# A change to a kernel

A Trainium2 kernel in Tile for eight cores. Each change is traced through the code before it is run; then its result is given, and at the end why.

## The inputs

From the reference program:

~~~python
kernel_name = 'mk_conv_preact_d2_conv_nchw384_a4d7be'
~~~

The reference program's inputs, by name, type and shape, before any split over the cores:

~~~text
x: bfloat16 [2, 384, 256, 256]
L0_conv_fft_filter: bfloat16 [384, 8, 5]
L0_conv_w_in: bfloat16 [384, 384]
L0_conv_w_dw: bfloat16 [384, 1, 3, 3]
L0_conv_w_out: bfloat16 [384, 192]
L1_conv_alpha_detail: bfloat16 [1, 384, 1, 1]
~~~

## The kernel

This version passes the check below.

~~~python
from collections import deque
import numpy as np
import ml_dtypes
from concourse import mybir
import concourse.bass as bass
from concourse.libnrt import fabric_of, logical_to_physical_core_id, PhysicalAddress
from concourse.kernels.custom_comms.mesh import tile_mesh_alltoall_device, tile_mesh_allgather_device
BF = mybir.dt.bfloat16
FP = mybir.dt.float32
ACT = mybir.ActivationFunctionType
ALU = mybir.AluOpType
AX = mybir.AxisListType
GR = [list(range(8))]
CH = 578
GD = 36
NCH = 4 * CH
G4 = 17 * 128
GX = 132
def input_shard_spec():
    return {
        "x": (None, None, None, ("core_a", "core_b", "hbm")),
        "L1_conv_alpha_detail": (None, ("core_a", "core_b", "hbm"), None, None),
    }
def _pct(k, n, m, trig="cos"):
    R = (k - 1) / 2.0
    co = np.arange(-(k // 2), k // 2 + 1, dtype=np.float32)
    yy, xx = np.meshgrid(co, co, indexing="ij")
    r = np.sqrt(xx * xx + yy * yy)
    th = np.arctan2(yy, xx)
    rn = r / R
    radial = np.cos(np.pi * n * rn) * (rn <= 1.0 + 1e-06).astype(np.float32)
    ang = np.cos(m * th) if trig == "cos" else np.sin(m * th)
    W = radial * ang
    d = np.abs(W).sum()
    if d > 1e-06:
        W = W / d
    return W.astype(np.float32)
def _px(r, c):
    return r * 16 + c
def _tables():
    t = {}
    B64 = np.zeros((40, 64), np.float32)
    for ky in range(8):
        for kx in range(5):
            w = 1.0 if kx in (0, 4) else 2.0
            for dy in range(8):
                for dx in range(8):
                    B64[ky * 5 + kx, dy * 8 + dx] = w * np.cos(2 * np.pi * (ky * dy + kx * dx) / 8) / 64
    t["b64"] = B64
    selc = np.zeros((64, 64, 128), np.float32)
    for rp in range(8):
        for cp in range(8):
            for cq in range(16):
                for rq in range(8):
                    selc[((rp - rq) % 8) * 8 + (cp - cq) % 8, rp * 8 + cp, _px(rq, cq)] = 1
    pm = np.zeros((128, 2), np.float32)
    pm[np.arange(128), (np.arange(128) % 16) // 8] = 1
    t["pm"] = pm
    t["selc"] = selc
    seld = np.zeros((9, 128, 128), np.float32)
    selh = np.zeros((18, 128, 128), np.float32)
    for ro in range(8):
        for co in range(16):
            o = _px(ro, co)
            for dy in (-1, 0, 1):
                for dx in (-1, 0, 1):
                    tap = (dy + 1) * 3 + dx + 1
                    r, c = ro + dy, co + dx
                    if 0 <= r < 8 and 0 <= c < 16:
                        seld[tap, o, _px(r, c)] = 1
                        continue
                    if r == -1 and 0 <= c < 16:
                        h, st = c, 16
                    elif r == 8 and 0 <= c < 16:
                        h, st = 32 + c, 16
                    elif c == -1 and 0 <= r < 8:
                        h, st = 64 + r, 8
                    elif c == 16 and 0 <= r < 8:
                        h, st = 80 + r, 8
                    else:
                        h, st = {(-1, -1): 96, (-1, 16): 98, (8, -1): 100, (8, 16): 102}[(r, c)], 1
                    selh[tap, o, h] = 1
                    selh[9 + tap, o, h + st] = 1
    t["seld"] = seld
    t["selh"] = selh
    cfg = [(1, 0), (2, 0), (0, 1), (1, 1), (2, 1), (0, 2), (1, 2), (2, 2)]
    def bands(W):
        main = np.zeros((128, 128), np.float32)
        halo = np.zeros((115, 128), np.float32)
        for ro in range(8):
            for co in range(16):
                o = ro * 16 + co
                for dy in range(-2, 3):
                    for dx in range(-2, 3):
                        w = W[dy + 2, dx + 2]
                        if dx * dx + dy * dy > 4:
                            continue
                        r, c = ro + dy, co + dx
                        if 0 <= r < 8 and 0 <= c < 16:
                            main[_px(r, c), o] += w
                            continue
                        if r < 0 or r > 7:
                            if 0 <= c < 16:
                                h = {-2: 0, -1: 16, 8: 64, 9: 80}[r] + c
                            else:
                                h = {(-1, -1): 32, (-1, 16): 33, (8, -1): 96, (8, 16): 97}[(r, c)]
                        else:
                            h = {-2: 34, -1: 42, 16: 98, 17: 106}[c] + r
                        halo[h, o] += w
        return main, halo
    am, ah = bands(_pct(5, 0, 0))
    t["amain"], t["ahalo"] = am, ah
    kcs = np.zeros((8, 128, 256), np.float32)
    khs = np.zeros((8, 115, 256), np.float32)
    eps = np.zeros((8, 1), np.float32)
    for i, (n, m) in enumerate(cfg):
        kcs[i, :, :128], khs[i, :, :128] = bands(_pct(5, n, m, "cos"))
        if m:
            kcs[i, :, 128:], khs[i, :, 128:] = bands(_pct(5, n, m, "sin"))
            eps[i, 0] = 1e-4
    t["kcs"], t["khs"], t["eps"] = kcs, khs, eps
    gm = np.zeros((128, 3, 32), np.float32)
    gmt = np.zeros((32, 3, 128), np.float32)
    for b in range(3):
        for p in range(128):
            gm[p, b, (b * 128 + p) // 12] = 1.0 / 96
            gmt[(b * 128 + p) // 12, b, p] = 1
    t["gm"], t["gmt"] = gm, gmt
    return t
def kernel(tc, ins, outs):
    nc = tc.nc
    x, out = ins["x"], outs[0]
    filt, w_in = ins["L0_conv_fft_filter"], ins["L0_conv_w_in"]
    w_dw, w_out = ins["L0_conv_w_dw"], ins["L0_conv_w_out"]
    alpha = ins["L1_conv_alpha_detail"]
    pid = nc.partition_id()
    fab = fabric_of("TRN2")
    tb = _tables()
    bf = lambda a: np.ascontiguousarray(a).astype(ml_dtypes.bfloat16)
    d_pm = nc.inline_tensor(tb["pm"], "t_pm")
    d_b64 = nc.inline_tensor(tb["b64"], "t_b64")
    d_selc = nc.inline_tensor(bf(tb["selc"]), "t_selc")
    d_seld = nc.inline_tensor(bf(tb["seld"]), "t_seld")
    d_selh = nc.inline_tensor(bf(tb["selh"]), "t_selh")
    d_am = nc.inline_tensor(tb["amain"], "t_am")
    d_ah = nc.inline_tensor(tb["ahalo"], "t_ah")
    d_kcs = nc.inline_tensor(bf(tb["kcs"]), "t_kcs")
    d_khs = nc.inline_tensor(bf(tb["khs"]), "t_khs")
    d_eps = nc.inline_tensor(np.broadcast_to(tb["eps"][:, None, :], (8, 128, 1)).astype(np.float32), "t_eps")
    d_gm = nc.inline_tensor(tb["gm"], "t_gm")
    d_gmt = nc.inline_tensor(tb["gmt"], "t_gmt")
    hot_ = np.zeros((115, 128), np.float32)
    hot_[114] = 1
    d_hot = nc.inline_tensor(hot_, "t_hot")
    d_s4 = nc.inline_tensor(np.repeat(np.eye(4, dtype=np.float32), 32, axis=1), "t_s4")
    d_id = nc.inline_tensor(bf(np.eye(128)), "t_id")
    d_idf = nc.inline_tensor(np.eye(128, dtype=np.float32), "t_idf")
    T_d = [[nc.dram_tensor(f"T_d{b}{h}", [128, 8, 1536], BF) for h in range(2)] for b in range(2)]
    G_d = [[nc.dram_tensor(f"G_d{b}{h}", [128, 8, 768], BF) for h in range(2)] for b in range(2)]
    X_d = [[nc.dram_tensor(f"X_d{b}{h}", [128, 8, 1536], BF) for h in range(2)] for b in range(2)]
    dma = nc.sync.dma_start
    evn = [0]
    def evict(o, i, w=None):
        evn[0] += 1
        if (evn[0] & 1 if w is None else w):
            nc.scalar.copy(o, i)
        else:
            nc.vector.tensor_copy(o, i)
    with tc.sbuf_pool(name="cst", bufs=1) as cst, tc.psum_pool(name="ps", bufs=4) as pp, tc.manual_schedule():
        def ps(dt=FP):
            if dt is FP:
                return pp.tile([128, 2, 512], FP, name="ps", tag="ps")
            return pp.tile([128, 2, 1024], BF, name="psb", tag="ps")
        ident = cst.tile([128, 128], BF, name="ident")
        ones = cst.tile([128, 128], FP, name="ones")
        epst = cst.tile([128, 1], FP, name="epst")
        sc1 = [cst.tile([128, 3, 2], FP, name=f"sc1_{b}") for b in range(2)]
        Xn = [cst.tile([128, 2 * GX + G4], BF, name=f"Xn{i}") for i in range(2)]
        H2 = [cst.tile([115, G4], BF, name=f"H2{i}") for i in range(2)]
        KM = [cst.tile([128, 384], BF, name=f"KM{i}") for i in range(2)]
        KH = [cst.tile([115, 384], BF, name=f"KH{i}") for i in range(2)]
        am = cst.tile([128, 128], FP, name="am")
        ah = cst.tile([115, 128], FP, name="ah")
        hot = cst.tile([115, 128], FP, name="hot")
        idf = cst.tile([128, 128], FP, name="idf")
        epsd = cst.tile([128, 1], FP, name="epsd")
        alb = cst.tile([4, 12], BF, name="alb")
        al4 = cst.tile([4, 12], FP, name="al4")
        sel4 = cst.tile([4, 128], FP, name="sel4")
        al = cst.tile([128, 12], FP, name="al")
        def xload(t, b, q, n, eng=nc.sync):
            eng.dma_start(out=t, in_=x[b, :, q * n:(q + 1) * n, :].rearrange("(k c) h w -> c k (h w)", c=128))
        class GN1:
            def __init__(self, b, pool, n, tag, bufs, eng):
                self.eng = eng
                self.b, self.pool, self.n, self.tag, self.bufs = b, pool, n, tag, bufs
                self.nj = n * 32 // 512
                self.st = pool.tile([128, 3, 16, 6], FP, name="st", tag="st", bufs=1)
            def load(self, q):
                t = self.pool.tile([128, 3, self.n * 32], BF, name="xs", tag=self.tag, bufs=self.bufs)
                xload(t[:], self.b, q, self.n, self.eng)
                return t
            def step(self, q, t):
                for k in range(3):
                    for j in range(self.nj):
                        nc.vector.bn_stats(out=self.st[:, k, q * self.nj + j, :], in_=t[:, k, j * 512:(j + 1) * 512])
            def gather(self):
                pool, st = self.pool, self.st
                mv = pool.tile([128, 3, 2], FP, name="mv", tag="mv", bufs=1)
                for k in range(3):
                    nc.vector.bn_aggr(out=mv[:, k, :], in_=st[:, k])
                sq = pool.tile([128, 3, 1], FP, name="sq", tag="sq", bufs=1)
                nc.vector.tensor_tensor(sq[:], mv[:, :, 0:1], mv[:, :, 0:1], ALU.mult)
                nc.vector.tensor_tensor(mv[:, :, 1:2], mv[:, :, 1:2], sq[:], ALU.add)
                self.every = pool.tile([128, 8, 6], FP, name="every", tag="every", bufs=1)
                tile_mesh_allgather_device(tc, self.every[:], mv[:].rearrange("p a b -> p (a b)"), "R p f -> S p R f", replica_groups=GR, stream="a")
            def finish(self):
                pool = self.pool
                tot = pool.tile([128, 6], FP, name="tot", tag="tot", bufs=1)
                nc.vector.tensor_reduce(tot[:], self.every[:].rearrange("p r f -> p f r"), AX.X, ALU.add)
                pt = ps()
                for k in range(3):
                    nc.tensor.matmul(pt[0:32, 0, 0:2], lhsT=gm[:, k, :], rhs=tot[:, 2 * k:2 * k + 2], start=(k == 0), stop=(k == 2))
                gs_ = pool.tile([32, 2], FP, name="gs_", tag="gs_", bufs=1)
                nc.vector.tensor_copy(gs_[:], pt[0:32, 0, 0:2])
                g2 = pool.tile([32, 2], FP, name="g2", tag="g2", bufs=1)
                nc.vector.tensor_tensor(g2[:, 0:1], gs_[:, 0:1], gs_[:, 0:1], ALU.mult)
                nc.vector.tensor_tensor(g2[:, 0:1], gs_[:, 1:2], g2[:, 0:1], ALU.subtract)
                nc.scalar.activation(g2[:, 1:2], g2[:, 0:1], ACT.Sqrt, bias=epst[0:32, :])
                nc.vector.reciprocal(gs_[:, 1:2], g2[:, 1:2])
                pt = ps()
                for k in range(3):
                    nc.tensor.matmul(pt[:, 0, 2 * k:2 * k + 2], lhsT=gmt[:, k, :], rhs=gs_[:], start=True, stop=True)
                nc.vector.tensor_copy(sc1[self.b][:].rearrange("p a b -> p (a b)"), pt[:, 0, 0:6])
        class L1:
            def __init__(self, lp, kp, nland):
                self.lp = lp
                self.xb = deque((Xn[i], H2[i]) for i in range(2))
                self.xi = {}
                self.look = 1
                self.done = 0
                self.land = [kp.tile([128, 7, 1024], BF, name=f"land{i}") for i in range(nland)]
                self.nl = 0
                self.grp = {}
                self.pend = []
            def load(self, g):
                Xc = self.lp.tile([128, 2, 16, 3, 64], BF, name="Xc", tag="Xc", bufs=1)
                for hf in range(2):
                    dma(out=Xc[:, hf].rearrange("p (r k) c f -> p r (k c f)", k=2), in_=X_d[g // 4][hf][:, :, (g % 4) * 384:(g % 4 + 1) * 384])
                self.grp[g] = [Xc]
            def bn(self, g, part):
                Xc = self.grp[g][0]
                if part == 0:
                    self.st = self.lp.tile([128, 12, 6], FP, name="st1", tag="st1")
                fl = Xc[:].rearrange("p h r e f -> p (h r e f)")
                for j in range(part * 3, part * 3 + 3):
                    nc.vector.bn_stats(out=self.st[:, j, :], in_=fl[:, j * 512:(j + 1) * 512])
            def stat(self, g):
                lp = self.lp
                n = g % 2
                st = self.st
                mv = lp.tile([128, 2], FP, name="mv1", tag="mv1")
                nc.vector.bn_aggr(out=mv[:], in_=st[:])
                sq = lp.tile([128, 4], FP, name="sq1", tag="sq1")
                nc.vector.tensor_tensor(sq[:, 0:1], mv[:, 0:1], mv[:, 0:1], ALU.mult)
                nc.vector.tensor_tensor(mv[:, 1:2], mv[:, 1:2], sq[:, 0:1], ALU.add)
                pt = ps()
                nc.tensor.matmul(pt[:, 0, 0:2], lhsT=ones[:], rhs=mv[:], start=True, stop=True)
                nc.vector.tensor_copy(mv[:], pt[:, 0, 0:2])
                nc.vector.tensor_tensor(sq[:, 0:1], mv[:, 0:1], mv[:, 0:1], ALU.mult)
                nc.vector.tensor_tensor(sq[:, 0:1], mv[:, 1:2], sq[:, 0:1], ALU.subtract)
                nc.scalar.activation(sq[:, 1:2], sq[:, 0:1], ACT.Sqrt, bias=epst[:])
                nc.vector.reciprocal(sq[:, 2:3], sq[:, 1:2])
                nc.vector.tensor_scalar(sq[:, 3:4], sq[:, 1:2], -1.0, None, ALU.add)
                nc.vector.scalar_tensor_tensor(KM[n][:, 0:128], idf[:], sq[:, 3:4], am[:], ALU.mult, ALU.add)
                nc.vector.scalar_tensor_tensor(KH[n][:, 0:128], hot[:], mv[0:115, 0:1], ah[:], ALU.mult, ALU.add)
                self.grp[g] += [mv, sq]
            def norm(self, i):
                g, e = divmod(i, 3)
                Xc, mv, sq = self.grp[g]
                X, H = self.xi[i] = self.xb.popleft()
                xv = X[:, GX:GX + G4].rearrange("p (r c f) -> p r c f", c=4, f=32)
                for hf in range(2):
                    nc.vector.tensor_scalar(xv[:, 0:16, :, hf * 16:hf * 16 + 16], Xc[:, hf, :, e].rearrange("p r (c f) -> p r c f", c=4),
                                            mv[:, 0:1], sq[:, 2:3], ALU.subtract, ALU.mult)
                for h0, h1, src, sh in ((0, 32, X[96:128], -1), (32, 33, X[127:128], -129), (33, 34, X[112:113], 127),
                                        (64, 96, X[0:32], 1), (96, 97, X[15:16], -127), (97, 98, X[0:1], 129),
                                        (34, 42, X[14:128:16], -128), (42, 50, X[15:128:16], -128),
                                        (98, 106, X[0:128:16], 128), (106, 114, X[1:128:16], 128)):
                    dma(out=H[h0:h1, :], in_=src[:, GX + sh:GX + sh + G4])
            def mask(self, i):
                H = self.xi[i][1]
                hm = H[:].rearrange("p (a f) -> p a f", f=32)
                nc.vector.memset(hm[0:34, :, 0:1], 0.0)
                nc.vector.memset(hm[64:98, :, 31:32], 0.0)
            def outs(self):
                for f in self.pend:
                    f()
                self.pend = []
            def rnd(self, i, aux):
                b, lp = i // 12, self.lp
                n = (i // 3) % 2
                ri = i % 12
                bufs = self.xi.pop(i)
                self.xb.append(bufs)
                X = bufs[0][:, GX:GX + G4].rearrange("p (r f) -> p r f", f=128)
                Hh = bufs[1][:].rearrange("p (r f) -> p r f", f=128)
                ot = lp.tile([128, 8, 16, 16], BF, name="ot", tag="ot")
                def front(pc):
                    pt = ps()
                    for u in range(2):
                        nc.tensor.matmul(pt[:, u, 0:384], lhsT=X[:, pc + u, :], rhs=KM[n][:], start=True, stop=False)
                        nc.tensor.matmul(pt[:, u, 0:384], lhsT=Hh[:, pc + u, :], rhs=KH[n][:], start=False, stop=True)
                    sq = lp.tile([128, 2, 256], BF, name="sqr", tag="sqr")
                    nc.scalar.activation(sq[:], pt[:, :, 128:384], ACT.Square)
                    dt = lp.tile([128, 2, 128], BF, name="det", tag="det")
                    nc.vector.tensor_tensor(dt[:], sq[:, :, 0:128], sq[:, :, 128:256], ALU.add)
                    return pt, dt, pc
                def back(pt, dt, pc):
                    nc.scalar.activation(dt[:], dt[:], ACT.Sqrt, bias=epsd[:])
                    for u in range(2):
                        nc.vector.scalar_tensor_tensor(ot[:, :, pc + u, :], dt[:, u].rearrange("p (r c) -> p r c", c=16), al[:, ri:ri + 1],
                                                       pt[:, u, 0:128].rearrange("p (r c) -> p r c", c=16), ALU.mult, ALU.add)
                prev = None
                for pc in range(0, 16, 2):
                    cur = front(pc)
                    if aux:
                        aux.pop(0)()
                    if prev:
                        back(*prev)
                    prev = cur
                    if pc < 14:
                        yield
                back(*prev)
                for f in aux:
                    f()
                if i + 1 < 24:
                    self.mask(i + 1)
                for h in range(2):
                    ld = self.land[self.nl % len(self.land)]
                    self.nl += 1
                    src = ot[:, h * 4:h * 4 + 4].rearrange("p r a c -> p (r a c)")
                    with tc.collective(replica_groups=GR, shared_outs=[ld[:]], sems=1, stream=f"g{self.nl % 2}", alternate_barrier_sems=True) as cc:
                        for arm in tc.SwitchCoreId([mybir.EngineType.Pool], n=128):
                            rank = arm.logical % 8
                            if rank == 0:
                                cc.wait_entry_barrier(synchronizes=[ld[:]])
                                cc.wait_inc(cc.sems[0], INC_TOTAL, acquire=[ld[:]])
                                continue
                            l0 = arm.logical - rank
                            dphys = logical_to_physical_core_id(l0, arm.node_id_4)
                            pa0 = PhysicalAddress.from_phys(dphys, node_id=arm.node_id_4) if isinstance(dphys, int) else dphys
                            mask = fab.reachable_engines(arm.pa.rid, arm.pa.pnc // 2, pa0.rid, pa0.pnc // 2)
                            cc.remote_dma(ld[:, rank - 1, :], src, remote_sem=cc.sems[0], pid=pa0.pnc, routing_id=pa0.rid, dma_engine_mask=mask)
                    ov = out[b].rearrange("(s k) (p r) w -> s k p (r w)", k=48, r=8)[1:8, 4 * ri:4 * ri + 4, :, h * 1024:(h + 1) * 1024]
                    self.pend.append(lambda ov=ov, ld=ld: nc.gpsimd.dma_start(out=ov.rearrange("s k p f -> (k p) s f"), in_=ld[:], cond=(pid == 0)))
                self.outs()
                self.pend.append(lambda: nc.gpsimd.dma_start(out=out[b, 4 * ri:4 * ri + 4].rearrange("c (p r) w -> (c p) (r w)", r=8), in_=ot[:].rearrange("p r a c -> p (r a c)"), cond=(pid == 0)))
                self.outs()
                yield
            def addx(self, pool):
                X = pool.tile([128, 2 * GX + G4], BF, name="Xn2")
                H = pool.tile([115, G4], BF, name="H22")
                nc.gpsimd.memset(X[:], 0.0)
                nc.gpsimd.memset(H[:], 1.0)
                self.xb.appendleft((X, H))
                self.look = 2
            def prep(self, upto):
                tasks = []
                while self.done <= min(upto, 23):
                    j = self.done
                    g = j // 3
                    if j % 3 == 0:
                        tasks += [lambda p=p, g=g: self.bn(g, p) for p in range(4)]
                        tasks.append(lambda g=g: self.stat(g))
                    tasks.append(lambda j=j: self.norm(j))
                    if j % 3 == 2 and g < 7 and g != 3:
                        tasks.append(lambda g=g: self.load(g + 1))
                    self.done += 1
                return tasks
            def steps(self):
                self.load(0)
                yield
                for t in self.prep(0):
                    t()
                    yield
                self.mask(0)
                for i in range(24):
                    aux = self.prep(i + self.look)
                    if i == 9:
                        aux.append(lambda: self.load(4))
                    yield from self.rnd(i, aux)
        with tc.sbuf_pool(name="l0w", bufs=1) as wp:
            winT = wp.tile([128, 3, 384], BF, name="winT")
            woutT = wp.tile([96, 2, 384], BF, name="woutT")
            Wm = wp.tile([128, 48, 128], BF, name="Wm")
            WH = wp.tile([128, 48, 128], BF, name="WH")
            WE = wp.tile([128, 48, 96], BF, name="WE")
            gm = wp.tile([128, 3, 32], FP, name="gm")
            gmt = wp.tile([32, 3, 128], FP, name="gmt")
            Es = [wp.tile([128, 2 * GD + NCH], BF, name=f"Eb{i}") for i in range(2)]
            Hb = [wp.tile([128, NCH], BF, name=f"Hb{i}") for i in range(2)]
            with tc.sbuf_pool(name="prep", bufs=1) as pr, tc.sbuf_pool(name="gnp", bufs=3) as gp:
                gn = GN1(0, gp, 32, "xs", 3, nc.sync)
                xs = [gn.load(q) for q in range(3)]
                nc.vector.memset(epst[:], 1e-5)
                nc.vector.memset(ones[:], 1.0 / 128)
                nat = pr.tile([48, 128], BF, name="nat")
                nc.vector.memset(nat[:], 0.0)
                dma2 = nc.scalar.dma_start
                dma2(out=ident[:], in_=d_id[:])
                for h in range(2):
                    sl = slice(24 * h, 24 * h + 24)
                    ch = bass.ds(pid * 24 + 192 * h, 24)
                    dma2(out=nat[sl, 0:40], in_=filt[ch, :, :].rearrange("a k l -> a (k l)"))
                    dma2(out=nat[sl, 96:105], in_=w_dw[ch, :, :, :].rearrange("a o k l -> a (o k l)"))
                    dma2(out=nat[sl, 64 + 9 * h:73 + 9 * h], in_=w_dw[ch, :, :, :].rearrange("a o k l -> a (o k l)"))
                b64 = pr.tile([40, 64], FP, name="b64")
                dma2(out=b64[:], in_=d_b64[:])
                selt = pr.tile([128, 128, 128], BF, name="selt")
                selc, selh, seld = selt[0:64, 0:64], selt[64:82], selt[96:105]
                pm = pr.tile([128, 2], FP, name="pm")
                wn = pr.tile([128, 3, 384], BF, name="wn")
                wo = pr.tile([128, 3, 192], BF, name="wo")
                dma2(out=pm[:], in_=d_pm[:])
                dma3 = nc.gpsimd.dma_start
                dma3(out=selc, in_=d_selc[:])
                dma3(out=wn[:], in_=w_in[:, :].rearrange("(k c) d -> c k d", c=128))
                dma3(out=seld, in_=d_seld[:])
                dma3(out=wo[:], in_=w_out[:, :].rearrange("(k c) d -> c k d", c=128))
                dma3(out=selh, in_=d_selh[:])
                dma3(out=gm[:], in_=d_gm[:])
                dma3(out=gmt[:], in_=d_gmt[:])
                nc.gpsimd.memset(WE[:], 0.0)
                pb = ps(BF)
                nc.tensor.transpose(pb[:, 0, 0:48], nat[:], ident[0:48, 0:48])
                FT = pr.tile([40, 48], FP, name="FT")
                wtap = pr.tile([128, 48], BF, name="wtap")
                w18, w9 = wtap[64:82], wtap[96:105]
                nc.scalar.copy(FT[:], pb[0:40, 0, 0:48])
                nc.scalar.copy(w18, pb[64:82, 0, 0:48])
                nc.scalar.copy(w9, pb[96:105, 0, 0:48])
                pt = ps()
                nc.tensor.matmul(pt[0:64, 0, 0:48], lhsT=b64[:], rhs=FT[:], start=True, stop=True)
                hh = pr.tile([64, 48], BF, name="hh")
                nc.scalar.copy(hh[:], pt[0:64, 0, 0:48])
                wo2 = pr.tile([128, 3, 2, 96], BF, name="wo2")
                for k in range(3):
                    nc.scalar.copy(wo2[:, k].rearrange("p c (r i) -> p c r i", i=12), wo[:, k, :].rearrange("p (r c i) -> p c r i", c=2, i=12))
                for k in range(3):
                    pb = ps(BF)
                    for j in range(3):
                        nc.tensor.transpose(pb[:, 0, j * 128:(j + 1) * 128], wn[:, j, k * 128:(k + 1) * 128], ident[:])
                    wv = winT[:, k, :].rearrange("p (s a i) -> p s a i", a=2, i=4)
                    for a in range(2):
                        nc.scalar.copy(wv[:, :, a, :], pb[:, 0, a * 192:(a + 1) * 192].rearrange("p (s i) -> p s i", i=4))
                for k in range(3):
                    pb = ps(BF)
                    for cc in range(2):
                        nc.tensor.transpose(pb[0:96, 0, cc * 128:(cc + 1) * 128], wo2[:, k, cc, :], ident[:])
                    nc.scalar.copy(woutT[:, :, k * 128:(k + 1) * 128], pb[0:96, 0, 0:256].rearrange("p (c o) -> p c o", c=2))
                Csb = pr.tile([128, 48, 128], BF, name="Csb")
                Dsb = pr.tile([128, 48, 128], BF, name="Dsb")
                def table(sel, rhs, dst):
                    for g in range(8):
                        pt = ps()
                        for q in range(16):
                            nc.tensor.matmul(pt[:, q // 8, (q % 8) * 48:(q % 8) * 48 + 48], lhsT=sel[:, g * 16 + q, :], rhs=rhs, start=True, stop=True)
                        nc.scalar.copy(dst[:, :, g * 16:g * 16 + 16].rearrange("p c (h o) -> p h o c", h=2),
                                       pt[:, :, 0:384].rearrange("p h (o c) -> p h o c", c=48))
                for g in range(4):
                    pt = ps()
                    for q in range(16):
                        nc.tensor.matmul(pt[:, q // 8, (q % 8) * 48:(q % 8) * 48 + 48], lhsT=selc[:, g * 16 + q, :], rhs=hh[:], start=True, stop=True)
                    for k in range(2):
                        for r2 in range(2):
                            o = (g * 2 + r2) * 16 + k * 8
                            iv = pt[:, r2, 0:384].rearrange("p (o c) -> p o c", c=48)
                            ov = Csb[:, :, o:o + 8].rearrange("p c o -> p o c")
                            nc.scalar.mul(ov, iv, pm[:, k:k + 1])
                table(seld, w9, Dsb)
                for h in range(2):
                    cs = slice(24 * h, 24 * h + 24)
                    nc.gpsimd.tensor_copy(WE[:, cs, 16 * h:16 * h + 16], Csb[:, cs, 112:128])
                    nc.gpsimd.tensor_copy(WE[:, cs, 32 + 16 * h:48 + 16 * h], Csb[:, cs, 0:16])
                    nc.gpsimd.tensor_copy(WE[:, cs, 64 + 8 * h:72 + 8 * h], Csb[:, cs, 15:128:16])
                    nc.gpsimd.tensor_copy(WE[:, cs, 80 + 8 * h:88 + 8 * h], Csb[:, cs, 0:128:16])
                for g in range(6):
                    pt = ps()
                    for q in range(8):
                        j = g * 8 + q
                        nc.tensor.matmul(pt[:, q // 4, (q % 4) * 128:(q % 4) * 128 + 128], lhsT=Csb[:, j, :], rhs=Dsb[:, j, :], start=True, stop=True)
                    nc.scalar.copy(Wm[:, g * 8:(g + 1) * 8, :].rearrange("p (a c) o -> p a (c o)", a=2), pt[:])
                for q in range(8):
                    if q + 3 < 8:
                        xs.append(gn.load(q + 3))
                    gn.step(q, xs[q])
                table(selh, w18, WH)
                for i in range(2):
                    nc.gpsimd.memset(Hb[i][:], 0.0)
                    nc.gpsimd.memset(Es[i][:], 0.0)
                gn.gather()
                gn.finish()
                for o, i_ in ((am, d_am), (ah, d_ah), (hot, d_hot), (idf, d_idf), (sel4, d_s4)):
                    dma3(out=o[:], in_=i_[:])
                dma3(out=epsd[:], in_=d_eps[bass.ds(pid, 1), :, :].rearrange("a p f -> (a p) f"))
                dma3(out=alb[:], in_=alpha[:, :, :, :].rearrange("a (g c) h w -> c (a h w g)", c=4))
                for i in range(2):
                    dma3(out=KM[i][:, 128:384], in_=d_kcs[bass.ds(pid, 1), :, :].rearrange("a p f -> (a p) f"))
                    dma3(out=KH[i][:, 128:384], in_=d_khs[bass.ds(pid, 1), :, :].rearrange("a p f -> (a p) f"))
                    nc.gpsimd.memset(Xn[i][:], 0.0)
                    nc.gpsimd.memset(H2[i][:], 1.0)
            class L0:
                uid = 0
                def __init__(self, b, lp, ngt, nt, nxc, nbig, hq):
                    self.hq = hq
                    self.b, self.lp, self.ngt, self.nt, self.nxc, self.nbig = b, lp, ngt, nt, nxc, nbig
                def a2a(self, dst, src):
                    tile_mesh_alltoall_device(tc, dst[:], src[:], "R p S f -> S p R f", replica_groups=GR, stream="a")
                def phase(self, f):
                    L0.uid += 1
                    with tc.sbuf_pool(name=f"ph{L0.uid}", bufs=2) as self.sp:
                        yield from f()
                def xc_load(self, q):
                    xc = self.sp.tile([128, 3, 512], BF, name="xc", tag="xc", bufs=self.nxc)
                    xload(xc[:], self.b, q, 16)
                    return xc
                def in_conv(self):
                    b, lp = self.b, self.lp
                    xcs = [self.xc_load(q) for q in range(self.nxc)]
                    def relay(q):
                        xc = xcs[q]
                        xr = self.sp.tile([128, 3, 2, 256], BF, name="xr", tag="xr", bufs=3)
                        for blk in range(3):
                            nc.vector.tensor_scalar(xr[:, blk].rearrange("p k (h c) -> p k h c", c=16),
                                                    xc[:, blk].rearrange("p (h k w) -> p k h w", k=2, w=16),
                                                    sc1[b][:, blk, 0:1], sc1[b][:, blk, 1:2], ALU.subtract, ALU.mult)
                        if q + self.nxc < 16:
                            xcs.append(self.xc_load(q + self.nxc))
                        return xr
                    nxt = relay(0)
                    for q in range(16):
                        hf, q8 = divmod(q, 8)
                        if q8 == 0:
                            tl = lp.tile([128, 8, 1536], BF, name="tl", tag="big", bufs=self.nbig)
                            tlv = tl[:].rearrange("p s (j f) -> p (s j) f", f=32)
                        xr = nxt
                        for k in range(2):
                            pt = ps()
                            for u in range(2):
                                for blk in range(3):
                                    nc.tensor.matmul(pt[:, u, 0:384], lhsT=xr[:, blk, k, u * 128:u * 128 + 128], rhs=winT[:, blk, :], start=(blk == 0), stop=(blk == 2))
                            if k == 0 and q < 15:
                                nxt = relay(q + 1)
                            f0 = k * 16 + q8 * 2
                            evict(tlv[:, :, f0:f0 + 2].rearrange("p j f -> p f j"), pt[:, :, 0:384])
                            if k == 0:
                                yield 1.2
                        if q8 == 7:
                            self.a2a(T_d[b][hf], tl)
                        yield 1.2
                def tload(self, s):
                    T = self.sp.tile([128, 2, 8, 8, 32], BF, name="T", tag="T", bufs=self.nt)
                    for hf in range(2):
                        dma(out=T[:, hf].rearrange("p r a f -> p r (a f)"), in_=T_d[self.b][hf][:, :, s * 256:(s + 1) * 256])
                    return T
                def estage(self, s, T):
                    H, Eb = Hb[s % 2], Es[s % 2]
                    for i in range(4):
                        if i == 2:
                            yield 1.1
                        pt = ps()
                        for ab in range(2):
                            nc.tensor.matmul(pt[0:96, 0, :], lhsT=WE[:, ab * 24 + s * 4 + i, :], rhs=T[:, :, :, ab * 4 + i, :], start=(ab == 0), stop=(ab == 1))
                        ov = Eb[0:96, GD + i * CH:GD + (i + 1) * CH].rearrange("p (c f) -> p c f", f=34)[:, 0:16, 0:32].rearrange("p c (h f) -> p h c f", h=2)
                        iv = pt[0:96, 0, :].rearrange("p (h c f) -> p h c f", h=2, c=16)
                        if i % 2:
                            nc.vector.tensor_copy(ov, iv)
                        else:
                            nc.scalar.copy(ov, iv)
                    for h0, h1, src, sh in ((0, 32, Eb[0:32], -1), (32, 64, Eb[32:64], 1), (64, 80, Eb[64:80], -34), (80, 96, Eb[80:96], 34),
                                            (96, 98, Eb[15:32:16], -35), (98, 100, Eb[0:17:16], 33),
                                            (100, 102, Eb[47:64:16], -33), (102, 104, Eb[32:49:16], 35)):
                        self.hq.dma_start(out=H[h0:h1, :], in_=src[:, GD + sh:GD + sh + NCH])
                    yield 1.1
                def zstage(self, s, T, gt):
                    lp = self.lp
                    Hv = Hb[s % 2][:].rearrange("p (a c f) -> p a c f", a=4, f=34)
                    for i in range(4):
                        pt = ps()
                        hv = Hv[:, i, 0:16, 0:32].rearrange("p c (h f) -> p h c f", h=2)
                        for ab in range(2):
                            j = ab * 24 + s * 4 + i
                            nc.tensor.matmul(pt[:, ab, :], lhsT=Wm[:, j, :], rhs=T[:, :, :, ab * 4 + i, :], start=True, stop=False)
                            nc.tensor.matmul(pt[:, ab, :], lhsT=WH[:, j, :], rhs=hv, start=False, stop=True)
                        ga = self.sp.tile([128, 512], BF, name="ga", tag="ga")
                        nc.scalar.activation(ga[:], pt[:, 0, :], ACT.Gelu)
                        ci = (s % 3) * 4 + i
                        ov = gt[:].rearrange("p d (h c f) -> p c h d f", h=2, c=12)[:, ci]
                        nc.vector.tensor_tensor(ov, pt[:, 1, :].rearrange("p (h d f) -> p h d f", h=2, d=8),
                                                ga[:].rearrange("p (h d f) -> p h d f", h=2, d=8), ALU.mult)
                        yield 1.1
                def spec(self):
                    Ts = {i: self.tload(i) for i in range(self.nt)}
                    yield from self.estage(0, Ts[0])
                    for s in range(6):
                        if s < 5:
                            yield from self.estage(s + 1, Ts[s + 1])
                        if s % 3 == 0:
                            gt = self.lp.tile([128, 8, 768], BF, name="gt", tag="gt", bufs=self.ngt)
                        yield from self.zstage(s, Ts.pop(s), gt)
                        if s + self.nt < 6:
                            Ts[s + self.nt] = self.tload(s + self.nt)
                        if s % 3 == 2:
                            self.a2a(G_d[self.b][s // 3], gt)
                def out_conv(self):
                    b, lp = self.b, self.lp
                    xcs = [self.xc_load(q) for q in range(self.nxc)]
                    gsd = {}
                    def gload(hf):
                        gsd[hf] = gs = lp.tile([128, 2, 96, 32], BF, name="gs", tag="gt", bufs=self.ngt)
                        for cc in range(2):
                            dma(out=gs[:, cc].rearrange("p (r c) f -> p r (c f)", c=12), in_=G_d[b][cc][:, :, hf * 384:(hf + 1) * 384])
                    def relay(q):
                        hf, q8 = divmod(q, 8)
                        if q8 == 0 and hf not in gsd:
                            gload(hf)
                        gs = gsd[hf]
                        xc = xcs[q]
                        xr = self.sp.tile([128, 3, 2, 256], BF, name="xr", tag="xr", bufs=3)
                        for blk in range(3):
                            nc.vector.tensor_copy(xr[:, blk].rearrange("p k (h c) -> p k h c", c=16),
                                                  xc[:, blk].rearrange("p (h k w) -> p k h w", k=2, w=16))
                        if q + self.nxc < 16:
                            xcs.append(self.xc_load(q + self.nxc))
                        gc = self.sp.tile([128, 4, 2, 96], BF, name="gc", tag="gc")
                        for k in range(2):
                            f0 = k * 16 + q8 * 2
                            nc.vector.tensor_copy(gc[:, k * 2:k * 2 + 2].rearrange("p u a c -> p u (a c)"),
                                                  gs[:].rearrange("p a c f -> p f (a c)")[:, f0:f0 + 2])
                        if q8 == 0 and hf == 0 and self.ngt > 1:
                            gload(1)
                        return xr, gc
                    def turn(q, gc):
                        pb = ps(BF)
                        for v in range(4):
                            for cc in range(2):
                                nc.tensor.transpose(pb[0:96, 0, (v * 2 + cc) * 128:(v * 2 + cc + 1) * 128], gc[:, v, cc, :], ident[:])
                        gT = self.sp.tile([96, 8, 128], BF, name="gT", tag="gT")
                        evict(gT[:].rearrange("p a b -> p (a b)"), pb[0:96, 0, :], 1)
                        return gT
                    rl = [relay(0), relay(1)]
                    gTs = [turn(0, rl[0][1])]
                    for q in range(16):
                        hf, q8 = divmod(q, 8)
                        if q8 == 0:
                            xl = lp.tile([128, 8, 1536], BF, name="xl", tag="big", bufs=self.nbig)
                            xlv = xl[:].rearrange("p s (g k c f) -> p (s g) k c f", g=4, k=2, c=12)
                        xr, gT = rl[q][0], gTs[q]
                        if q < 15:
                            gTs.append(turn(q + 1, rl[q + 1][1]))
                        if q < 14:
                            rl.append(relay(q + 2))
                        yield .8
                        for k in range(2):
                            pt = ps()
                            for u in range(2):
                                for blk in range(3):
                                    nc.tensor.matmul(pt[:, u, blk * 128:(blk + 1) * 128], lhsT=xr[:, blk, k, u * 128:u * 128 + 128], rhs=ident[:], start=(blk == 0), stop=False)
                                for cc in range(2):
                                    nc.tensor.matmul(pt[:, u, 0:384], lhsT=gT[:, (k * 2 + u) * 2 + cc, :], rhs=woutT[:, cc, :], start=False, stop=(cc == 1))
                            for u in range(2):
                                evict(xlv[:, :, k, :, q8 * 2 + u], pt[:, u, 0:384].rearrange("p (s c) -> p s c", c=12), u)
                            if k == 0:
                                yield .9
                        if q8 == 7:
                            self.a2a(X_d[b][hf], xl)
                        yield .9
            with tc.sbuf_pool(name="l0a", bufs=2) as lp:
                l0 = L0(0, lp, 2, 3, 4, 2, nc.sync)
                gn = GN1(1, lp, 16, "xs", 2, nc.gpsimd)
                xs = []
                for n, _ in enumerate(l0.phase(l0.in_conv)):
                    if n >= 29:
                        if len(xs) < 2:
                            xs.append(gn.load(len(xs)))
                q = 0
                for n, _ in enumerate(l0.phase(l0.spec)):
                    if n % 2 == 1 and q < 16:
                        gn.step(q, xs[q])
                        q += 1
                        if len(xs) < 16:
                            xs.append(gn.load(len(xs)))
                for n, _ in enumerate(l0.phase(l0.out_conv)):
                    if n == 4:
                        gn.gather()
                    elif n == 30:
                        gn.finish()
                nc.vector.tensor_copy(al4[:], alb[:])
                pt = ps()
                nc.tensor.matmul(pt[:, 0, 0:12], lhsT=sel4[:], rhs=al4[:], start=True, stop=True)
                nc.vector.tensor_copy(al[:], pt[:, 0, 0:12])
            with tc.sbuf_pool(name="l1", bufs=2) as lp1, tc.sbuf_pool(name="l1k", bufs=1) as kp:
                l1 = L1(lp1, kp, 2)
                B = l1.steps()
                with tc.sbuf_pool(name="l0b", bufs=2) as lp:
                    l0 = L0(1, lp, 1, 2, 3, 1, nc.sync)
                    state = [0.0, 0]
                    rate = 9 * 8 / 135.0
                    def run(gen):
                        for c in gen:
                            state[0] += c
                            while state[1] < (state[0] - 18) * rate:
                                next(B)
                                state[1] += 1
                    def gap(n):
                        for _ in range(n):
                            next(B)
                    run(l0.phase(l0.in_conv))
                    gap(8)
                    run(l0.phase(l0.spec))
                    gap(8)
                    run(l0.phase(l0.out_conv))
                with tc.sbuf_pool(name="l1x", bufs=1) as xp:
                    l1.land += [xp.tile([128, 7, 1024], BF, name=f"landx{i}") for i in range(3)]
                    l1.addx(xp)
                    for _ in B:
                        pass
INC_TOTAL = 3 * 16 + 4 * 8
~~~

## The check

Each version is built for the chip and then run in the instruction-level simulator with its race detector on. The run must end, and the outputs must be finite and agree with the reference within bounds. A version can fail by a data race, a semaphore race, a deadlock, NaN or inf, wrong values, a read of memory that it has not written, or a refusal by the build. The simulator fills memory that was never written with NaN and refuses most reads of bytes that still belong to an earlier tile. Tile gives a tile its slot at its first write; tiles of one tag take their slots in the order in which the code first writes them, while other ready work may be reordered; a deadlock over slots is found when the kernel is built.

## Change 1, to the kernel above

~~~diff
--- before.py
+++ after.py
@@ -326,6 +326,8 @@
                     cur = front(pc)
                     if aux:
                         aux.pop(0)()
+                    if pc in (0, 4, 8) and self.pend:
+                        self.pend.pop(0)()
                     if prev:
                         back(*prev)
                     prev = cur
@@ -354,15 +356,14 @@
                             cc.remote_dma(ld[:, rank - 1, :], src, remote_sem=cc.sems[0], pid=pa0.pnc, routing_id=pa0.rid, dma_engine_mask=mask)
                     ov = out[b].rearrange("(s k) (p r) w -> s k p (r w)", k=48, r=8)[1:8, 4 * ri:4 * ri + 4, :, h * 1024:(h + 1) * 1024]
                     self.pend.append(lambda ov=ov, ld=ld: nc.gpsimd.dma_start(out=ov.rearrange("s k p f -> (k p) s f"), in_=ld[:], cond=(pid == 0)))
-                self.outs()
                 self.pend.append(lambda: nc.gpsimd.dma_start(out=out[b, 4 * ri:4 * ri + 4].rearrange("c (p r) w -> (c p) (r w)", r=8), in_=ot[:].rearrange("p r a c -> p (r a c)"), cond=(pid == 0)))
-                self.outs()
                 yield
             def addx(self, pool):
                 X = pool.tile([128, 2 * GX + G4], BF, name="Xn2")
                 H = pool.tile([115, G4], BF, name="H22")
-                nc.gpsimd.memset(X[:], 0.0)
-                nc.gpsimd.memset(H[:], 1.0)
+                nc.vector.memset(X[:, 0:GX], 0.0)
+                nc.vector.memset(X[:, GX + 16 * 128:], 0.0)
+                nc.vector.memset(H[96:115, :], 1.0)
                 self.xb.appendleft((X, H))
                 self.look = 2
             def prep(self, upto):
@@ -390,6 +391,7 @@
                     if i == 9:
                         aux.append(lambda: self.load(4))
                     yield from self.rnd(i, aux)
+                self.outs()
         with tc.sbuf_pool(name="l0w", bufs=1) as wp:
             winT = wp.tile([128, 3, 384], BF, name="winT")
             woutT = wp.tile([96, 2, 384], BF, name="woutT")
@@ -399,7 +401,7 @@
             gm = wp.tile([128, 3, 32], FP, name="gm")
             gmt = wp.tile([32, 3, 128], FP, name="gmt")
             Es = [wp.tile([128, 2 * GD + NCH], BF, name=f"Eb{i}") for i in range(2)]
-            Hb = [wp.tile([128, NCH], BF, name=f"Hb{i}") for i in range(2)]
+            Hb = [wp.tile([128, NCH], BF, name=f"Hb{i}") for i in range(3)]
             with tc.sbuf_pool(name="prep", bufs=1) as pr, tc.sbuf_pool(name="gnp", bufs=3) as gp:
                 gn = GN1(0, gp, 32, "xs", 3, nc.sync)
                 xs = [gn.load(q) for q in range(3)]
@@ -496,9 +498,8 @@
                         xs.append(gn.load(q + 3))
                     gn.step(q, xs[q])
                 table(selh, w18, WH)
-                for i in range(2):
-                    nc.gpsimd.memset(Hb[i][:], 0.0)
-                    nc.gpsimd.memset(Es[i][:], 0.0)
+                for t in Es + Hb:
+                    nc.gpsimd.memset(t[:], 0.0)
                 gn.gather()
                 gn.finish()
                 for o, i_ in ((am, d_am), (ah, d_ah), (hot, d_hot), (idf, d_idf), (sel4, d_s4)):
@@ -565,7 +566,7 @@
                         dma(out=T[:, hf].rearrange("p r a f -> p r (a f)"), in_=T_d[self.b][hf][:, :, s * 256:(s + 1) * 256])
                     return T
                 def estage(self, s, T):
-                    H, Eb = Hb[s % 2], Es[s % 2]
+                    H, Eb = Hb[s % 3], Es[s % 2]
                     for i in range(4):
                         if i == 2:
                             yield 1.1
@@ -585,7 +586,7 @@
                     yield 1.1
                 def zstage(self, s, T, gt):
                     lp = self.lp
-                    Hv = Hb[s % 2][:].rearrange("p (a c f) -> p a c f", a=4, f=34)
+                    Hv = Hb[s % 3][:].rearrange("p (a c f) -> p a c f", a=4, f=34)
                     for i in range(4):
                         pt = ps()
                         hv = Hv[:, i, 0:16, 0:32].rearrange("p c (h f) -> p h c f", h=2)
@@ -603,9 +604,10 @@
                 def spec(self):
                     Ts = {i: self.tload(i) for i in range(self.nt)}
                     yield from self.estage(0, Ts[0])
+                    yield from self.estage(1, Ts[1])
                     for s in range(6):
-                        if s < 5:
-                            yield from self.estage(s + 1, Ts[s + 1])
+                        if s < 4:
+                            yield from self.estage(s + 2, Ts[s + 2])
                         if s % 3 == 0:
                             gt = self.lp.tile([128, 8, 768], BF, name="gt", tag="gt", bufs=self.ngt)
                         yield from self.zstage(s, Ts.pop(s), gt)
@@ -677,7 +679,7 @@
                             self.a2a(X_d[b][hf], xl)
                         yield .9
             with tc.sbuf_pool(name="l0a", bufs=2) as lp:
-                l0 = L0(0, lp, 2, 3, 4, 2, nc.sync)
+                l0 = L0(0, lp, 2, 4, 4, 2, nc.sync)
                 gn = GN1(1, lp, 16, "xs", 2, nc.gpsimd)
                 xs = []
                 for n, _ in enumerate(l0.phase(l0.in_conv)):
@@ -704,7 +706,7 @@
                 l1 = L1(lp1, kp, 2)
                 B = l1.steps()
                 with tc.sbuf_pool(name="l0b", bufs=2) as lp:
-                    l0 = L0(1, lp, 1, 2, 3, 1, nc.sync)
+                    l0 = L0(1, lp, 1, 4, 3, 1, nc.sync)
                     state = [0.0, 0]
                     rate = 9 * 8 / 135.0
                     def run(gen):
~~~

### Trace

1. The hunks, in the diff's order.
- `rnd`: at `pc in (0, 4, 8)` one entry of `self.pend` is popped and issued. Touches the Pool queue, `land` and `ot`.
- `rnd` tail: both `self.outs()` calls go, so three output DMAs per round are carried into the next round.
- `addx`: two whole-tile Pool memsets become three Vector memsets: `X[:, 0:GX]`, `X[:, GX + 16 * 128:]`, `H[96:115, :]`.
- `steps`: a final `self.outs()`.
- `Hb`: 2 to 3 buffers; the memset loop becomes `for t in Es + Hb`.
- `estage`, `zstage`: `Hb[s % 2]` becomes `Hb[s % 3]`.
- `spec`: `estage` runs two ahead.
- `L0(0, ...)`: `nt` 3 to 4. `L0(1, ...)`: `nt` 2 to 4 (tag `T`).

2. Deferred outputs. Each round appends `ov` for h=0, `ov` for h=1, then the `ot` DMA. The next round pops at pc 0, 4 and 8: exactly three. Does a late closure see a changed `b`, `ri` or `ot`? Each call of `rnd` is its own generator frame, and `ov` and `ld` are bound as defaults, so the values stay. Could `ot` lose its slot? Tag `ot` has two slots. `ot(i)` is last read by the pop at pc 8 of round i+1, and `ot(i+2)` is first written in round i+2. No cycle.

3. Landing buffers. With two `land` tiles, round i+1 reuses land of round i only in its `for h in range(2)` block, after pc 14, so the pops at pc 0 and 4 come first in code order. At the switch to five, the pending reads of the last round are likewise issued before the next collective. Each `ld` read also stays behind its own `cc.wait_inc(cc.sems[0], INC_TOTAL, acquire=[ld[:]])` on Pool. The last round's three are issued by `self.outs()` in `steps`, while pool `l1x` is open, because `for _ in B` exhausts the generator. Nothing here changes a semaphore count.

4. `spec` by hand. `Ts` holds 0 to 3. `estage(0)` and `estage(1)` run. s=0: `estage(2, Ts[2])`, `zstage(0)`, `tload(4)`. s=1: `estage(3, Ts[3])`, `zstage(1)`, `tload(5)`. s=2: `estage(4, Ts[4])`, loaded at s=0. s=3: `estage(5)`. s=4 and 5 run only `zstage`. No missing key. With four slots, `tload(4)` takes the slot of T0, whose readers are `estage(0)` and `zstage(0)`, both already written in code.

5. `Hb` rotation. At s=1 `estage(3)` rewrites `Hb[0]`, after `zstage(0)` read it; `Hb[1]` and `Hb[2]` hold stages 1 and 2. `Es[s % 2]` at `estage(2)` is rewritten after the halo DMAs of `estage(0)` were issued; that write-after-read is on one tracked tile. Rows 104 to 127 of the third `Hb` get zeros from the new loop before `zstage`. Closed.

6. Yield counts. Six `estage` calls give 12 yields and six `zstage` calls give 24, so 36 as before; odd n occurs 18 times, covering 16 `gn.step` calls. For the second batch the costs sum to 38.4 + 39.6 + 41.6 = 119.6; (119.6 − 18) × 72/135 = 54.2, so 55 steps, plus 16 from `gap`: 71. `steps` spends 7 before round 0, leaving 64, which is eight rounds. So `addx` comes at the boundary before round 8, and `load(4)` at i=9 still follows `X_d[1]`.

7. Space, at the fullest point (`l0b` with `spec`), with 32-byte padding.
- `cst`: `Xn` 2 × 4896, `H2` 2 × 4352, `KM` and `KH` 3072, the rest 3616: 25184.
- `l0w`: 2304 + 1536 + 12288 + 12288 + 9216 + 384 + 1536 + 9536 + 3 × 4640 = 63008.
- `l1`: 12288 + 576 + 64 + 64 + 8192 + 2048 + 1024 = 24256. `l1k`: 28672.
- `l0b`: 24576 + 12288 = 36864. Phase: `T` 4 × 8192 + `ga` 2048 = 34816.
- Total 212800. The Trainium skill's page on SBUF gives 224 KiB less 16 KiB of descriptor scratch, about 208 KiB. It fits, narrowly. `l0a` needs about 204000. Closed, narrowly.

8. `addx`, tile `X`. Width 2 × 132 + 2176 = 2440. The memsets cover 0 to 131 and 2180 to 2439. `norm` writes `xv[:, 0:16, :, ...]` with both `hf` halves, so 132 to 2179. All columns are covered before the halo DMAs read `GX + sh` ranges. Closed.

9. `addx`, tile `H`. `nc.vector.memset(H[96:115, :], 1.0)` covers rows 96 to 114, including the ones row 114 that `hot` uses. Who writes 0 to 95? The DMAs of `norm` list (0,32), (32,33), (33,34), (34,42), (42,50), (64,96), (96,97), (97,98), (98,106), (106,114). Rows 50 to 63 are in none of them. `mask` writes rows 0:34 and 64:98 only. The deleted `nc.gpsimd.memset(H[:], 1.0)` was the only writer of rows 50 to 63.

10. Are those rows read? `Hh = bufs[1][:]` spans 115 partitions, and `lhsT=Hh[:, pc + u, :]` with `rhs=KH[n][:]` contracts over all of them. `bands` never uses rows 50 to 63 (`{-2: 34, -1: 42}` plus r ends at 49), so the weights there are zero. That does not remove the read, and zero times NaN is NaN.

11. What do those bytes hold? `H22` belongs to pool `l1x`, opened after `l0b` closes at offset 141120. If pools stack, three `landx` of 14336 and `Xn2` of 4896 put it at 189024 to 193376, which lay within slots of `T` (177984 to 210752), 128-partition tiles from `spec`. The bytes then still belong to an earlier tile, which the simulator refuses. `self.xb.appendleft((X, H))` makes this pair the next one `norm` takes, so a front matmul soon after round 8 reads it.

12. Ranking. The deferred DMAs and the deeper `spec` pipeline close, and space fits narrowly. The partial memset of `H22` leaves rows 50 to 63 without a writer on every schedule, and the first matmul on that tile reads them. Forecast: refusal for a read of bytes still holding an earlier tile's data; NaN is the less likely shape.

Verdict before the run: it reads memory that it has not written, or goes out of bounds (chance of passing: 4 in 100).

### Result

The version read memory that it had not written, or went out of bounds.

~~~text
concourse.bass_interp.WorkerFailure: Worker process crashed during simulation: 1 (exit code 1), 2 (exit code 1), 3 (exit code 1), 4 (exit code 1), 5 (exit code 1), 6 (exit code 1), 7 (exit code 1), 8 (exit code 1)
Worker 1 raised RuntimeError: Attempt to read data for sbuf tensor H22_7304 (id: 513) accessed memory that's potentially conflicting with
- xr_6845 (line 632, id: 498)
(The other workers' errors are in this exception's `raised`, and on stderr.)
~~~

## Trying a fix

Step 9 found it: rows 50 to 63 of `H22` have no writer. `H22_7304` is that tile; `xr_6845`, not the `T` that step 11 named, is the earlier tenant, its slots at 187200 to 196416 covering 189024 to 193376. Those rows need one finite write.

~~~diff
--- before.py
+++ after.py
@@ -364,4 +364,5 @@
                 nc.vector.memset(X[:, 0:GX], 0.0)
                 nc.vector.memset(X[:, GX + 16 * 128:], 0.0)
+                nc.vector.memset(H[32:64, :], 1.0)
                 nc.vector.memset(H[96:115, :], 1.0)
                 self.xb.appendleft((X, H))
~~~

The memset writes rows 32 to 63, so with the halo DMAs and rows 96 to 114 every row of `H22` has a writer before the matmul. The DMAs overwrite rows 32 to 49 later, in tracked order. No tile or semaphore count is added and space is unchanged. The remaining risk is a fault later in the run, such as in the deferred outputs after round 8, which the crash could have hidden; it looks small. Chance of passing: 88 in 100.

The patched version passed the check.

The pass confirms that unwritten rows 50 to 63 were the fault, and it shows no further one behind it in the check; the patched version was not run on a chip. The patch cures the fault and keeps every part of the change. The memset also covers rows 32 to 49, which the halo DMAs of `norm` write anyway. The deferred outputs and the deeper `spec` pipeline passed together, and neither was tested alone.

## Why change 1 failed

The rule is the checker's: most reads of bytes that still belong to an earlier tile are refused, this matmul's among them, and a zero weight does not remove the read. Before the change `nc.gpsimd.memset(H[:], 1.0)` wrote the whole tile, including the rows that no DMA of `norm` reaches.

On a chip (not run) the result would likely stand. `bands` and `hot` leave rows 50 to 63 of `KH` zero, and by these offsets the leftover bytes are finite bf16 copies of the input, so they add nothing.

The trace in hindsight. The forecast was right, and steps 9 and 10 decided it. Step 11 names the wrong last owner: "lay within slots of `T` (177984 to 210752), 128-partition tiles from `spec`". A later phase had allocated `xr` over the same range: three `xc` slots of 3072 bytes start at 177984, and the three `xr` slots follow them. That step also rested on assumed stacking of the pools, and the message agrees with it. The patched version keeps the deferred outputs, the three `Hb` buffers and the four `T` slots, so the doubts about those are settled for the check.

To carry over. When a whole-tile memset is cut to the part thought to need it, list the rows that every later writer covers and compare them with the full partition span that the matmul reads; zero weights do not remove the read.
